# A change to a kernel

A Trainium2 kernel in raw Bass. Each change is traced through the code before it is run; then its result is given, and at the end why.

## The inputs

From the reference program:

~~~python
kernel_name = 'mk_xattn_seq_d4_seqx_r8_04a61a'
~~~

The reference program's inputs, by name, type and shape:

~~~text
x: float32 [16, 128, 256]
ctx_2048: float32 [16, 128, 256]
mask_Bx1x2048_bf1: bool [16, 1, 256]
mask_1x1xSxS2_fc1: float32 [1, 1, 128, 128]
mask_Bx1xSxS2_ff1: float32 [16, 1, 128, 128]
L0_xattn_ln1_scale: float32 [256]
L0_xattn_ln1_offset: float32 [256]
L0_xattn_wq1: float32 [256, 2048]
L0_xattn_bq1: float32 [2048]
L0_xattn_wk1: float32 [256, 2048]
L0_xattn_bk1: float32 [2048]
L0_xattn_wv1: float32 [256, 2048]
L0_xattn_bv1: float32 [2048]
L0_xattn_wo1: float32 [2048, 256]
L0_xattn_bo1: float32 [256]
L0_xattn_bias_k1: float32 [1, 1, 16, 128]
L0_xattn_bias_v1: float32 [1, 1, 16, 128]
L0_xattn_ln2_scale: float32 [256]
L0_xattn_ln2_offset: float32 [256]
L0_xattn_wq2: float32 [256, 2048]
L0_xattn_bq2: float32 [2048]
L0_xattn_wk2: float32 [256, 2048]
L0_xattn_bk2: float32 [2048]
L0_xattn_wv2: float32 [256, 2048]
L0_xattn_bv2: float32 [2048]
L0_xattn_wo2: float32 [2048, 256]
L0_xattn_bo2: float32 [256]
L0_xattn_bias_k2: float32 [1, 1, 16, 128]
L0_xattn_bias_v2: float32 [1, 1, 16, 128]
L0_xattn_ln_mlp_scale: float32 [256]
L0_xattn_ln_mlp_offset: float32 [256]
L0_xattn_w_fc1: float32 [256, 1024]
L0_xattn_b_fc1: float32 [1024]
L0_xattn_w_fc2: float32 [1024, 256]
L0_xattn_b_fc2: float32 [256]
L1_xattn_Wq: float32 [128, 128]
L1_xattn_bq: float32 [128]
L1_xattn_Wk: float32 [128, 128]
L1_xattn_bk: float32 [128]
L1_xattn_Wv: float32 [128, 128]
L1_xattn_bv: float32 [128]
L2_xattn_ln1_s: float32 [256]
L2_xattn_ln1_b: float32 [256]
L2_xattn_w_qkv: float32 [256, 768]
L2_xattn_b_qkv: float32 [768]
L2_xattn_w_ao: float32 [256, 256]
L2_xattn_b_ao: float32 [256]
L2_xattn_ln2_s: float32 [256]
L2_xattn_ln2_b: float32 [256]
L2_xattn_w_q: float32 [256, 256]
L2_xattn_b_q: float32 [256]
L2_xattn_w_kv: float32 [256, 512]
L2_xattn_b_kv: float32 [512]
L2_xattn_w_co: float32 [256, 256]
L2_xattn_b_co: float32 [256]
L2_xattn_ln3_s: float32 [256]
L2_xattn_ln3_b: float32 [256]
L2_xattn_w1: float32 [256, 1024]
L2_xattn_b1: float32 [1024]
L2_xattn_w2: float32 [1024, 256]
L2_xattn_b2: float32 [256]
L3_xattn_Wq: float32 [128, 128]
L3_xattn_Wk: float32 [128, 128]
L3_xattn_Wv: float32 [128, 128]
L3_xattn_Wo: float32 [128, 128]
L3_xattn_ln_q_g: float32 [128]
L3_xattn_ln_q_b: float32 [128]
L3_xattn_ln_kv_g: float32 [128]
L3_xattn_ln_kv_b: float32 [128]
L3_xattn_ffn_ln_g: float32 [128]
L3_xattn_ffn_ln_b: float32 [128]
L3_xattn_W1: float32 [128, 256]
L3_xattn_b1: float32 [256]
L3_xattn_W2: float32 [256, 128]
L3_xattn_b2: float32 [128]
~~~

## The kernel

This version passes the check below. Parts that the changes do not touch are left out, as marked.

~~~python
from contextlib import ExitStack
import numpy as np
import concourse.bass as bass
from concourse import mybir
from concourse.alu_op_type import AluOpType as ALU
F32 = mybir.dt.float32
F32R = mybir.dt.float32r
I32 = mybir.dt.int32
U8 = mybir.dt.uint8
ACT = mybir.ActivationFunctionType
X_AXIS = mybir.AxisListType.X
P = 128
B = 16
# ... lines 14 to 28 left out
ROUNDS = B // SLOTS
# ... lines 30 to 33 left out
PACK = 4
# ... lines 35 to 42 left out
class FeedForward:
    def __init__(self, sem):
        self.chain = sem("ff_chain")
        self.rows_normed = sem("ff_rows_normed")
        self.turned = sem("ff_turned")
        self.in_ready = sem("ff_in_ready")
        self.up_ready = sem("ff_up_ready")
        self.hidden_ready = sem("ff_hidden_ready")
        self.down_ready = sem("ff_down_ready")
        self.x_added = sem("ff_x_added")
class FeedForward3:
    def __init__(self, sem):
        self.chain = sem("ff3_chain")
        self.x_copied = sem("ff3_x_copied")
        self.turned = sem("ff3_turned")
# ... lines 58 to 61 left out
        self.hidden_ready = sem("ff3_hidden_ready")
        self.down_ready = sem("ff3_down_ready")
class Masked:
    def __init__(self, sem, name):
# ... lines 66 to 72 left out
        self.turned = sem(f"{name}_turned")
# ... lines 74 to 93 left out
        self.x_added = sem(f"{name}_x_added")
class Packed:
    def __init__(self, sem, name):
# ... lines 97 to 121 left out
        self.x_added = sem(f"{name}_x_added")
# ... lines 123 to 133 left out
def inverse_root(dve, chain, out, var, shifted, work):
    chain.link(dve.tensor_scalar(shifted, var, EPS, None, ALU.add))
    chain.link(dve.tensor_scalar(out.bitcast(I32), shifted.bitcast(I32), -0.5, 1597463007.0,
                                 ALU.mult, ALU.add))
    for _ in range(3):
        chain.link(dve.scalar_tensor_tensor(work, out, -0.5, out, ALU.mult, ALU.mult))
        chain.link(dve.tensor_tensor(work, work, shifted, ALU.mult))
        chain.link(dve.scalar_tensor_tensor(out, work, 1.5, out, ALU.add, ALU.mult))
def row_statistics(dve, chain, rows, stats, idle):
# ... lines 143 to 146 left out
    dve.sem_inc(idle, 1)
# ... lines 148 to 156 left out
def over_groups(engine, window):
# ... lines 158 to 160 left out
    with engine.Fori(0, PAIRS // 2 - 1) as i:
# ... lines 162 to 167 left out
def over_windows(engine, window):
    window(-1, 1, False, False, True, 0)
    window(0, 0, True, False, True, 0)
    with engine.Fori(0, B // SLOTS - 1) as i:
# ... lines 172 to 175 left out
def over_steps(engine, window):
# ... lines 177 to 179 left out
    with engine.Fori(0, B // SLOTS - 2) as i:
# ... lines 181 to 186 left out
def after(engine, sem, count):
    if not isinstance(count, int) or count > 0:
        engine.wait_ge(sem, count)
# ... lines 190 to 192 left out
def program(nc, t, out, outer):
    def sem(name):
        return outer.enter_context(nc.semaphore(name))
# ... lines 196 to 201 left out
    norm_rows = sbuf(outer, "norm_rows", [P, SLOTS, D])
# ... lines 203 to 213 left out
    b_up = sbuf(outer, "b_up", [P, 2, F0 // P])
# ... lines 215 to 309 left out
    idle = sem("idle")
# ... lines 311 to 344 left out
    x_added = sem("x_added")
    later_loaded = sem("later_loaded")
    weights2_loaded = sem("weights2_loaded")
# ... lines 348 to 362 left out
    n3.turned = sem("n3_turned")
# ... lines 364 to 386 left out
    small_loads += [(b_up[:, 0, :], column("L0_xattn_b_fc1")), (b_up[:, 1, :], column("L2_xattn_b1"))]
# ... lines 388 to 425 left out
    def _(pe):
# ... lines 427 to 441 left out
        def turn_normed(layer):
            with pe.Fori(0, ROUNDS) as i:
                r = ROUNDS * layer + i
# ... lines 445 to 450 left out
        def pairs(layer):
            pe.wait_ge(normed_low_ready, DC * ROUNDS * (layer + 1))
# ... lines 453 to 482 left out
            def window(g, k, pair, core, carry, following):
                gg = g + PAIRS * GROUPS * layer
                for b in range(GROUP):
# ... lines 486 to 501 left out
                            pe.wait_ge(probs_copied, ss - 1)
                        for h in range(2):
                            last = pe.transpose(wide_turned[:, h * P:(h + 1) * P], probs0[:, a, h, 0:P], ident[:, :])
                        last.then_inc(probs_turned, 1)
                    if following and b != 2:
                        project(gg + 1, k + 1, pair_number(layer, pair, k + 1), (0, 2, None, 5)[b])
                    if following and b == 2:
                        project(gg + 1, k + 1, pair_number(layer, pair, k + 1), 3)
                    if turns:
                        pe.wait_ge(probs_copied, ss)
                        pe.wait_ge(v_copied, 2 * gg + (b + 1) // 2)
                        if carry or layer or b >= 3:
                            pe.wait_ge(heads_split, ss - 2 + GROUP)
                        for h in range(2):
                            last = pe.matmul(wide_heads[a % 2][:, h * P:(h + 1) * P], v0[parity][:, a, h * P:(h + 1) * P],
                                             probs_t0[:, a, h, :], start=True, stop=True)
                        last.then_inc(heads_ready, 1)
                    if b >= 2 and core or b < 2 and carry:
                        a = (b - 2) % GROUP
                        slot = (k if b >= 2 else k - 1) // GROUPS % 2
                        pe.wait_ge(heads_split, ss - 1 + GROUP)
                        if a % 2 == 0 and (carry or layer):
                            pe.wait_ge(x_added, 2 * gg + b // 2 - 1 + ADD_CREDIT)
                        for h in range(2):
                            w = slice(h * D, (h + 1) * D)
                            last = product3(out_bank[:, a % 2 * D:(a % 2 + 1) * D], heads_high[:, h, a, :], heads_low[:, h, a, :],
                                            weights_high[slot][:, 3, w], weights_low[slot][:, 3, w], h == 0, h == 1)
                        if a % 2:
                            last.then_inc(out_ready, 1)
                    if following and b in (0, 2):
                        project(gg + 1, k + 1, pair_number(layer, pair, k + 1), (1, None, 4)[b])
# ... lines 533 to 547 stand in the diff
                        last = pe.matmul(bank[1 + f // 2][:, (f % 2) * D:(f % 2 + 1) * D], w_up[:, c, f * P:(f + 1) * P],
# ... lines 549 to 554 stand in the diff
                            pe.wait_ge(s.hidden_ready, F0 // P * r + f + 1)
# ... lines 556 to 561 stand in the diff
                    pe.wait_ge(s.k_low, 2 * b + j // (HN // 2) + 1)
                if j % PACK == 0:
                    pe.wait_ge(s.spread, PACKS * b + j // PACK + 1)
            if j >= 2 and core or j < 2 and carry:
                pe.wait_ge(s.exp_ready, HN * b + j - 1)
            if core:
                for unit in range(UNITS):
                    last = pe.matmul(score_bank[j % 2][:, unit * D:(unit + 1) * D], q_spread[u][:, j, unit * P:(unit + 1) * P],
                                     k_packed[u][:, j // PACK, :], start=True, stop=True)
                last.then_inc(s.scores, 1)
            if j >= 2 and core or j < 2 and carry:
                if carry or j >= 4:
                    pe.wait_ge(s.probs_copied, HN * b + j - 3)
                for c in range(UNITS):
                    for unit in range(UNITS):
                        last = pe.transpose(turn_bank[j % 2][:, (UNITS * c + unit) * P:(UNITS * c + unit + 1) * P],
                                            probs[j % 2][:, unit * D + c * P:unit * D + (c + 1) * P], ident[:, :])
                last.then_inc(s.probs_turned, 1)
            if j % PACK == 2 and (j > 2 and core or j == 2 and carry):
                g = (j - 2) // PACK - 1 if j > 2 else PACKS - 1
                v = vn[u] if j > 2 else vn[1 - u]
                if g == 0:
                    pe.wait_ge(s.v_ready, b + 1)
                pe.wait_ge(s.probs_copied, HN * b + j - 2)
                if carry or j > 6:
                    pe.wait_ge(s.sums_copied, PACKS * b + (j - 2) // PACK - 1)
                for c in range(UNITS):
                    for n in range(PACK):
                        last = pe.matmul(sum_bank[n * QUAD:(n + 1) * QUAD, 0:D], v[:, c, PACK * g + n, :],
                                         probs_t[(PACK * g + n) % 8][:, c * D:(c + 1) * D], start=c == 0, stop=c == UNITS - 1)
                last.then_inc(s.sums, 1)
# ... lines 593 to 612 left out
        def packed_sums_turned(s, b, core):
# ... lines 614 to 617 left out
            else:
                pe.wait_ge(s.x_added, b - 1)
# ... lines 620 to 623 left out
        def layer1():
# ... lines 625 to 633 left out
            def window(b, u, core, carry, following, turn):
                for j in range(HN if core or following else PACK * 2 + 2):
# ... lines 636 to 648 left out
                    if following and j == 12:
                        if carry:
                            pe.wait_ge(s.x_added, b)
# ... lines 652 to 658 left out
        def layer2(cross):
            s = n2
            pe.wait_ge(attention2_loaded, loads2_count)
            def window(b, u, core, carry, following, ahead, next_turn, ahead_turn):
                n = b + B * cross
                for j in range(STEPS):
                    g = STEPS * n + j
                    turns = j >= 2 and core or j < 2 and carry
                    if core:
# ... lines 668 to 670 left out
                        after(pe, s.masked, g - 1)
                        pe.matmul(score_bank[j % 2][:, :], qn[u][:, j // 2 * P:(j // 2 + 1) * P], km[u][:, j * BANK:(j + 1) * BANK],
                                  start=True, stop=True).then_inc(s.scores, 1)
                    if turns:
                        pe.wait_ge(s.exp_ready, g - 1)
                        after(pe, s.probs_copied, g - 2)
# ... lines 677 to 679 left out
                    if following and j == 0:
                        pe.wait_ge(s.in_ready, n + 2)
                        after(pe, s.qk_ready, n + 1)
# ... lines 683 to 694 left out
                    if carry and j == 2:
                        pe.wait_ge(s.sums_copied, STEPS * n)
                        after(pe, s.x_added, n - 1)
# ... lines 698 to 705 left out
                    if ahead and j == 3:
# ... lines 707 to 716 left out
                        last.then_inc(s.turned, 1)
                    if turns:
# ... lines 719 to 722 left out
                        after(pe, s.sums_copied, g - 3)
# ... lines 724 to 734 left out
        def layer3():
            s = n3
            pe.wait_ge(packed_ready, 2)
            def window(b, u, core, carry, following, turn):
                for j in range(HN if core or following else PACK * 2 + 2):
                    if core or carry:
                        packed_core(s, b, u, j, core, carry)
                    if following and j == 1:
# ... lines 743 to 748 left out
                        last.then_inc(s.turned, 1)
# ... lines 750 to 767 left out
                    if following and j == 12:
                        if carry:
                            pe.wait_ge(s.x_added, b)
# ... lines 771 to 777 left out
        def feed_forward3():
            s = ff3
            with pe.Fori(0, ROUNDS) as i:
                for u in range(SLOTS):
                    b = SLOTS * i + u
                    pe.wait_ge(s.x_copied, b + 1)
                    for n in range(2):
                        last = pe.transpose(bank[u][:, n * P:(n + 1) * P], placed[u][:, 0, n * P:(n + 1) * P], ident[:, :])
                    last.then_inc(s.turned, 1)
                for u in range(SLOTS):
                    b = SLOTS * i + u
                    pe.wait_ge(s.rows_normed, b + 1)
                    for n in range(2):
                        last = pe.transpose(bank[2 + u][:, n * P:(n + 1) * P], norm3[u][:, 0, n * P:(n + 1) * P], ident[:, :])
                    last.then_inc(s.turned_back, 1)
                for u in range(SLOTS):
                    b = SLOTS * i + u
                    pe.wait_ge(s.in_ready, b + 1)
                    for f in range(2):
                        last = pe.matmul(bank[4 + u][:, f * D:(f + 1) * D], w3_up[:, f * P:(f + 1) * P], ln_t3[u][:, 0, :],
                                         start=True, stop=True)
                    last.then_inc(s.up_ready, 1)
                for u in range(SLOTS):
                    b = SLOTS * i + u
                    pe.wait_ge(s.hidden_ready, 2 * (b + 1))
                    for f in range(2):
                        last = pe.matmul(bank[6 + u][:, 0:D], w3_down[:, f, :], hidden3[u][:, f, :], start=f == 0, stop=f == 1)
                    last.then_inc(s.down_ready, 1)
        turn_context()
        for layer in range(2):
            turn_normed(layer)
            pairs(layer)
        feed_forward(0, weights0_loaded)
# ... lines 811 to 817 stand in the diff
    def _(act):
        def split_context():
            for g in range(GROUPS):
                for c in range(DC):
                    act.wait_ge(rows_turned, DC * g + c + 1)
                    act.activation(ctx_high[:, c, g * TOK:(g + 1) * TOK], bank[2 * (g % 2) + c][:, :], ACT.Copy)\
                       .then_inc(ctx_high_ready, 1)
        def split_normed(layer):
            with act.Fori(0, ROUNDS) as i:
                for c in range(DC):
                    act.wait_ge(normed_ready, DC * (ROUNDS * layer + i) + c + 1)
                    act.sem_inc(idle, 1)
                    act.activation(normed_high[:, c, ds(i * SLOTS * P, SLOTS * P)], normed[:, c, :], ACT.Copy)\
                       .then_inc(normed_high_ready, 1)
        def pairs(layer):
            def copy_keys(gg, k, h):
                slot, n = k // GROUPS % 2, k % GROUPS
                keys = k0[k % 2]
                act.wait_ge(qk_ready, 4 * gg + 2 + h + 1)
                if n < 2:
                    act.activation(keys[:, h, :, P:P + 1], columns[slot][:, 2:3, h:h + 1].broadcast_to([P, GROUP, 1]), ACT.Copy)
                act.activation(keys[:, h, :, 0:P], project_bank[h][:, :].rearrange("p (b k) -> p b k", b=GROUP), ACT.Identity,
                               bias=columns[slot][:, 1, h:h + 1]).then_inc(k_copied, 1)
            def window(g, k, pair, core, carry, following):
                gg = g + PAIRS * GROUPS * layer
                for b in range(GROUP):
                    ss = GROUP * gg + b
                    turns = b > 0 and core or b == 0 and carry
                    a = (b - 1) % GROUP
                    if turns:
                        act.wait_ge(probs_turned, ss)
                        act.activation(probs_t0[:, a, :, :], wide_turned[:, 0:2 * P].rearrange("p (h q) -> p h q", h=2), ACT.Copy)\
                           .then_inc(probs_copied, 1)
                    if core:
                        act.wait_ge(max_ready, ss + 1)
                        for h in range(2):
                            last = act.activation(probs0[:, b, h, :], wide_scores[b % 2][:, h * KEYS0:(h + 1) * KEYS0], ACT.Exp,
                                                  bias=neg_max0[:, b, h:h + 1], accum_out=sums0[:, b, h:h + 1])
                        last.then_inc(exp_ready, 1)
                    if turns:
                        slot = (k if b else k - 1) // GROUPS % 2
                        act.wait_ge(heads_ready, ss)
                        for h in range(2):
                            last = act.activation(heads_high[:, h, a, :], wide_heads[a % 2][:, h * P:(h + 1) * P], ACT.Identity,
                                                  bias=columns[slot][:, 3, h:h + 1])
                        last.then_inc(heads_high_ready, 1)
                    if following and b in (1, 2):
                        copy_keys(gg + 1, k + 1, b - 1)
# ... lines 866 to 881 stand in the diff
                if j % PACK == 2 and (carry or j >= 10):
                    act.wait_ge(s.sums, PACKS * b + (j - 2) // PACK - 1)
                act.activation(probs_t[(j - 2) % 8][:, :], turn_bank[j % 2][:, :], ACT.Copy).then_inc(s.probs_copied, 1)
            if core:
                act.wait_ge(s.max_ready, HN * b + j + 1)
                for unit in range(UNITS):
                    part = slice(unit * D, (unit + 1) * D)
                    last = act.activation(probs[j % 2][:, part], score_bank[j % 2][:, part], ACT.Exp,
                                          bias=neg_max[j % 2][:, unit:unit + 1])
                last.then_inc(s.exp_ready, 1)
        def packed_high(s, b, u, j, at, q_bias, k_bias):
            n = b + 1
            for half in range(2):
                for name, projected, target, bias, ready in (("q", s.q_projected, q_packed[1 - u], q_bias, s.q_high),
                                                             ("k", s.k_projected, k_packed[1 - u], k_bias, s.k_high)):
                    if j == at[name] + half:
                        act.wait_ge(projected, 2 * n + half + 1)
                        if bias is None:
                            last = act.activation(target[:, 2 * half:2 * half + 2, :],
                                                  aux[2 * half][:, :].rearrange("p (g d) -> p g d", g=2), ACT.Copy)
                        else:
                            for k in range(2):
                                g = 2 * half + k
                                last = act.activation(target[:, g, :], aux[2 * half][:, k * D:(k + 1) * D], ACT.Identity,
                                                      bias=bias[:, g:g + 1])
                        last.then_inc(ready, 1)
        def layer1():
            s = n1
            act.wait_ge(packed_ready, 1)
            def window(b, u, core, carry, following, turn):
                for j in range(HN if core or following else PACK * 2 + 2):
# ... lines 913 to 917 left out
            act.wait_ge(s.x_added, B)
            act.activation(std_t[:, :, :], std_t[:, :, :], ACT.Sqrt).then_inc(std_ready, 1)
        def layer2(cross):
            s = n2
            norm = 3 + cross
            def window(b, u, core, carry, following, ahead, next_turn, ahead_turn):
                n = b + B * cross
                for j in range(STEPS):
                    g = STEPS * n + j
                    turns = j >= 2 and core or j < 2 and carry
                    if following and j == 1:
                        act.wait_ge(s.projected, n + 2)
                        for c in range(DC):
                            act.activation(qn[1 - u][:, c * P:(c + 1) * P], aux[1][:, c * P:(c + 1) * P], ACT.Identity,
                                           bias=b_q2[:, cross, c:c + 1], scale=SCALE2)
                        for c in range(DC):
                            last = act.activation(kn[1 - u][:, c * P:(c + 1) * P], aux[1][:, (DC + c) * P:(DC + c + 1) * P],
                                                  ACT.Identity, bias=b_qk2[:, cross, 1, c:c + 1])
                        last.then_inc(s.qk_ready, 1)
                    if turns:
                        act.wait_ge(s.probs_turned, g - 1)
                        after(act, s.sums, g - 3)
# ... lines 940 to 943 left out
                    if j >= 1 and core or j == 0 and carry:
                        act.wait_ge(s.max_ready, g)
                        k = (j - 1) % 2
                        for h in range(PACK):
                            part = slice(h * P, (h + 1) * P)
                            last = act.activation(probs[k][:, part], scores_masked[k][:, part], ACT.Exp, bias=neg_max[k][:, h:h + 1])
# ... lines 950 to 953 left out
                    if ahead and j == 3:
                        act.wait_ge(s.turned, n + 3)
                        for c in range(DC):
                            last = act.activation(rows_t[u][:, c, :], aux[0][:, c * P:(c + 1) * P], ACT.Identity,
                                                  bias=norm_offset[:, norm, c:c + 1], scale=norm_scale[:, norm, c:c + 1])
# ... lines 959 to 962 left out
        def layer3():
            s = n3
            def window(b, u, core, carry, following, turn):
                for j in range(HN if core or following else PACK * 2 + 2):
                    if core or carry:
                        packed_core(s, b, u, j, core, carry)
                    if following and j == 6:
                        act.wait_ge(s.turned_back, b + 2)
                        act.sem_inc(idle, 1)
                        act.activation(x[:, ds(b + 1, 1), :].rearrange("p a d -> p (a d)"), aux[0][:, 0:D], ACT.Identity,
                                       bias=ln3[:, 1:2], scale=ln3[:, 0:1])
                        act.activation(keys_in[:, :], aux[0][:, D:2 * D], ACT.Identity,
                                       bias=ln3[:, 3:4], scale=ln3[:, 2:3]).then_inc(s.in_ready, 1)
                    if carry and j == 8:
                        act.wait_ge(s.heads_turned, b)
                        act.activation(heads_t[0][:, :], aux[1][:, 0:D], ACT.Copy).then_inc(s.heads_copied, 1)
                    if following:
                        packed_high(s, b, u, j, dict(q=8, k=11), None, None)
            over_windows(act, window)
        def feed_forward3():
            s = ff3
            with act.Fori(0, ROUNDS) as i:
                for u in range(SLOTS):
                    act.wait_ge(s.turned_back, SLOTS * i + u + 1)
                    act.activation(ln_t3[u][:, 0, :], bank[2 + u][:, 0:D], ACT.Identity, bias=ln3[:, 5:6], scale=ln3[:, 4:5])\
                       .then_inc(s.in_ready, 1)
                for u in range(SLOTS):
                    act.wait_ge(s.up_ready, SLOTS * i + u + 1)
                    for f in range(2):
                        act.activation(hidden3[u][:, f, :], bank[4 + u][:, f * D:(f + 1) * D], ACT.Gelu, bias=b3_up[:, f:f + 1])\
                           .then_inc(s.hidden_ready, 1)
        split_context()
        for layer in range(2):
            split_normed(layer)
            pairs(layer)
        feed_forward(0, 2, ACT.Gelu)
# ... lines 999 to 1005 stand in the diff
    def _(dve):
        def spread_over(tile, shape, axis):
            return tile.unsqueeze(axis).broadcast_to(shape)
        def split_context():
            for g in range(GROUPS):
                tok = slice(g * TOK, (g + 1) * TOK)
                for c in range(DC):
                    dve.wait_ge(ctx_high_ready, DC * g + c + 1)
                    dve.tensor_tensor(ctx_low[:, c, tok], bank[2 * (g % 2) + c][:, :], ctx_high[:, c, tok].bitcast(F32),
                                      ALU.subtract).then_inc(ctx_low_ready, 1)
        def norm_two(chain, i, sem_ready):
            for u in range(SLOTS):
                chain.mark(dve.bn_stats(stats.sums[:, u, :], x[:, ds(SLOTS * i + u, 1), :].rearrange("p a d -> p (a d)")))
            chain.join()
            dve.sem_inc(idle, 1)
            for u in range(SLOTS):
                chain.mark(dve.bn_aggr(stats.mean_var[:, u, :], stats.sums[:, u, :]))
            chain.join()
            inverse_root(dve, chain, stats.rstd[:, 0:SLOTS], stats.mean_var[:, 0:SLOTS, 1], stats.shifted[:, 0:SLOTS],
                         stats.work[:, 0:SLOTS])
            for u in range(SLOTS):
                dve.tensor_scalar(norm_rows[:, u, :], x[:, ds(SLOTS * i + u, 1), :].rearrange("p a d -> p (a d)"),
                                  stats.mean_var[:, u, 0:1], stats.rstd[:, u:u + 1], ALU.subtract, ALU.mult)\
                   .then_inc(sem_ready, 1)
        NORM_TWO = 2 * SLOTS + 11
        def add_row_bias(chain, i, bias):
            both = x[:, ds(SLOTS * i, SLOTS), :]
            chain.mark(dve.tensor_tensor(both, both, row_bias[:, bias:bias + 1, :].broadcast_to([P, SLOTS, D]), ALU.add))
        def norm_and_split(layer):
            with dve.Fori(0, ROUNDS) as i:
                r = ROUNDS * layer + i
# ... lines 1037 to 1042 left out
                for c in range(DC):
                    dve.tensor_scalar(normed[:, c, :], bank[4][:, c * D:(c + 1) * D], norm_scale[:, layer, c:c + 1],
                                      norm_offset[:, layer, c:c + 1], ALU.mult, ALU.add).then_inc(normed_ready, 1)
# ... lines 1046 to 1049 left out
            dve.wait_ge(split_chain, (NORM_TWO + 1) * ROUNDS * (layer + 1))
        def pairs(layer):
            def copy_queries(gg, k, h):
                slot = k // GROUPS % 2
                dve.wait_ge(qk_ready, 4 * gg + h + 1)
                dve.tensor_scalar(q0[k % 2][:, h, :], project_bank[h][:, :], columns[slot][:, 0, h:h + 1], SCALE0, ALU.add, ALU.mult)\
                   .then_inc(q_copied, 1)
            def copy_values(gg, k, half):
                slot = k // GROUPS % 2
                dve.wait_ge(v_ready, 2 * gg + half + 1)
                dve.tensor_tensor(v0[k % 2][:, 2 * half:2 * half + 2, :], project_bank[half][:, :].rearrange("p (b d) -> p b d", b=2),
                                  value_bias[slot][:, :, :].broadcast_to([P, 2, D]), ALU.add).then_inc(v_copied, 1)
            def window(g, k, pair, core, carry, following):
                gg = g + PAIRS * GROUPS * layer
                for b in range(GROUP):
# ... lines 1065 to 1070 left out
                        dve.wait_ge(exp_ready, ss + 1)
                        chain.link(dve.reciprocal(inverse0[:, b, :], sums0[:, b, :]))
                        for h in range(2):
                            last = dve.tensor_scalar(probs0[:, b, h, 0:P], probs0[:, b, h, 0:P], inverse0[:, b, h:h + 1], None,
                                                     ALU.mult)
                        last.then_inc(probs_ready, 1)
                    if following and b == 0:
                        copy_queries(gg + 1, k + 1, 0)
                    if following and b == 3:
                        copy_values(gg + 1, k + 1, 1)
                    if b > 0 and core or b == 0 and carry:
                        a, slot = (b - 1) % GROUP, (k if b else k - 1) // GROUPS % 2
                        dve.wait_ge(heads_high_ready, ss)
                        for h in range(2):
                            last = dve.scalar_tensor_tensor(heads_low[:, h, a, :], wide_heads[a % 2][:, h * P:(h + 1) * P],
                                                            columns[slot][:, 3, h:h + 1], heads_high[:, h, a, :].bitcast(F32),
                                                            ALU.add, ALU.subtract)
                        last.then_inc(heads_split, 1)
                    if b == 3 and core or b == 1 and carry:
                        done = 2 * gg + b // 2
                        n, half = (k if b == 3 else k - 1) % GROUPS, 1 - b // 2
                        rows = x[:, GROUP * n + 2 * half:GROUP * n + 2 * half + 2, :]
                        dve.wait_ge(out_ready, done)
                        dve.wait_ge(x_added, done - 8 + ADD_CREDIT)
                        dve.tensor_tensor(rows, rows, out_bank[:, :].rearrange("p (b d) -> p b d", b=2), ALU.add).then_inc(x_added, 1)
                    if following and b == 0:
                        copy_queries(gg + 1, k + 1, 1)
                    if following and b == 2:
                        copy_values(gg + 1, k + 1, 0)
            over_groups(dve, window)
            dve.wait_ge(x_added, 8 * PAIRS * (layer + 1) + ADD_CREDIT)
# ... lines 1102 to 1119 stand in the diff
                                             ALU.mult))
                chain.mark(dve.tensor_copy(wk_packed[:, :, part, :], keys.rearrange("p (g r) -> p g r", g=PACKS)))
        def weighted(w, target, sums):
            return dve.tensor_tensor(target.rearrange("p (h e) -> p h e", h=HN), sums,
                                     inverse[:, w % 2, :].unsqueeze(2).broadcast_to([P, HN, sums.shape[2]]), ALU.mult)
        def packed_core(s, b, u, j, core, carry):
            if core:
                dve.wait_ge(s.scores, HN * b + j + 1)
                dve.tensor_reduce(neg_max[j % 2][:, 0:UNITS], score_bank[j % 2][:, :].rearrange("p (a k) -> p a k", a=UNITS),
                                  X_AXIS, ALU.max, negate=True).then_inc(s.max_ready, 1)
            if j % PACK == 3 and (j > 3 and core or j == 3 and carry):
                g = (j - 3) // PACK - 1 if j > 3 else PACKS - 1
                dve.wait_ge(s.sums, PACKS * b + (j - 3) // PACK)
                dve.tensor_copy(sums_copy[:, g, :], sum_bank[:, 0:D]).then_inc(s.sums_copied, 1)
        def packed_low(s, b, u, j, at, q_bias, k_bias):
            n = b + 1
            for half in range(2):
                for name, high, target, bias, quad, ready in (("q", s.q_high, q_packed[1 - u], q_bias, 2, s.q_low),
                                                              ("k", s.k_high, k_packed[1 - u], k_bias, 1, s.k_low)):
                    if j == at[name] + half:
                        dve.wait_ge(high, 2 * n + half + 1)
                        rows = slice(quad * QUAD, (quad + 1) * QUAD)
                        packs = slice(2 * half, 2 * half + 2)
                        full = aux[2 * half][rows, :].rearrange("p (g d) -> p g d", g=2)
                        if bias is None:
                            last = dve.tensor_tensor(target[rows, packs, :], full, target[rows, packs, :].bitcast(F32), ALU.subtract)
                        else:
                            for k in range(2):
                                g = 2 * half + k
                                last = dve.scalar_tensor_tensor(target[rows, g, :], full[:, k, :], bias[rows, g:g + 1],
                                                                target[rows, g, :].bitcast(F32), ALU.add, ALU.subtract)
                        last.then_inc(ready, 1)
        def layer1():
# ... lines 1153 to 1161 left out
            chain.mark(dve.tensor_scalar(self_mask[:, 1, :], self_mask[:, 0, :], NEG_BIG, -NEG_BIG, ALU.mult, ALU.add))
# ... lines 1163 to 1165 left out
            chain.link(dve.tensor_reduce(valid[:, :], mask_rows[:, :, :], X_AXIS, ALU.add))
# ... lines 1167 to 1173 left out
            chain.link(dve.tensor_reduce(part_of_head[:, :], head_of_8[:, 0:3 * PACK].rearrange("p (a h) -> p h a", a=3),
                                         X_AXIS, ALU.add))
            dve.sem_inc(packed_ready, 1)
            KEYS, VALUES, HEADS = 4, 6, 9
            def keys_of(b, u, turn, j):
# ... lines 1179 to 1183 left out
                if j == 0:
                    dve.wait_ge((s.loaded0, s.loaded1)[1 - u], 16 * (turn + 1))
                    chain.link(dve.tensor_tensor(scratch1[:, :], source, mask, ALU.mult))
                    chain.link(dve.tensor_reduce(key_mean[:, :], scratch1[:, :], X_AXIS, ALU.add))
# ... lines 1188 to 1190 left out
                else:
                    dve.tensor_scalar(keys_in[:, :], scratch1[:, :], key_mean[:, 0:1], None, ALU.add).then_inc(s.in_ready, 1)
            def values_of(b, u):
# ... lines 1194 to 1198 left out
                chain.link(dve.tensor_tensor(v, aux[1][:, 0:D].rearrange("p (c d) -> p c d", c=2),
                                             bv1[:, :, :].broadcast_to([P, 2, P]), ALU.add))
# ... lines 1201 to 1223 left out
            def window(b, u, core, carry, following, turn):
                for j in range(HN if core or following else PACK * 2 + 2):
                    if core or carry:
                        packed_core(s, b, u, j, core, carry)
                    if following and j < 3:
                        if core and j == 0:
                            dve.wait_ge(s.v_ready, b + 1)
                        keys_of(b, u, turn, j)
                    if carry and j in (5, 6):
                        moments(b, j - 5)
                    if carry and j == 8:
# ... lines 1235 to 1238 left out
                        dve.tensor_scalar(std_t[:, ds(b - 1, 1), :].rearrange("p a d -> p (a d)"), aux[1][:, D:2 * D], 0.0, None,
                                          ALU.max).then_inc(s.x_added, 1)
# ... lines 1241 to 1246 left out
            dve.wait_ge(s.x_added, B)
# ... lines 1248 to 1250 left out
            for half in range(2):
                part = slice(half * B // 2, (half + 1) * B // 2)
                chain.link(dve.tensor_tensor(hidden[:, :, :], x[:, part, :], x[:, part, :], ALU.mult))
                chain.link(dve.tensor_reduce(var[:, part], hidden[:, :, :], X_AXIS, ALU.add))
            chain.link(dve.tensor_reduce(mean, x[:, :, :], X_AXIS, ALU.add))
# ... lines 1256 to 1266 left out
            chain.link(dve.tensor_tensor(x[:, :, :], x[:, :, :], mean_t[:, :, :], ALU.add))
            chain.link(dve.tensor_tensor(x[:, :, :], x[:, :, :], mask_rows[:, :, :], ALU.mult))
        def layer2(cross):
# ... lines 1270 to 1276 left out
            def norm_row(n, b, u, j):
                chain = Chain(dve, s.norm_chain, NORM * n)
                row = x[:, ds(b, 1), :].rearrange("p a d -> p (a d)")
                if j == 0:
                    chain.mark(dve.bn_stats(stats.sums[:, 0, :], row))
                    chain.join()
                    dve.sem_inc(idle, 1)
# ... lines 1284 to 1288 left out
                elif j == 2:
# ... lines 1290 to 1293 left out
                    chain.link(dve.tensor_tensor(row, row, row_bias[:, 3 + cross, :], ALU.add))
            def window(b, u, core, carry, following, ahead, next_turn, ahead_turn):
                n = b + B * cross
                mask = cross_mask[u] if cross else self_mask
                for j in range(STEPS):
# ... lines 1299 to 1304 left out
                    if core:
                        wide = [P, PACK, P]
                        after(dve, s.exp_ready, g - 1)
# ... lines 1308 to 1313 left out
                    if following and j == 2:
                        dve.wait_ge(s.values, n + 2)
                        after(dve, s.sums, STEPS * n)
                        dve.tensor_tensor(vn[1 - u][:, 0, :, 0:16], aux[0][:, 0:D].rearrange("p (h e) -> p h e", h=HN),
                                          b_v2[:, cross, :].rearrange("p (h e) -> p h e", h=HN), ALU.add).then_inc(s.v_ready, 1)
# ... lines 1319 to 1323 left out
                    if following and cross and j == 3:
                        dve.wait_ge(s.mask_loaded[1 - u], 16 * (next_turn + 1))
                        Chain(dve, s.mask_chain, b + 1).link(
                            dve.tensor_scalar(cross_mask[1 - u][:, 1, :], cross_mask[1 - u][:, 0, :], NEG_BIG, -NEG_BIG,
                                              ALU.mult, ALU.add))
                    if carry and j == 3:
                        dve.wait_ge(s.result, n)
                        row = x[:, ds(b - 1, 1), :].rearrange("p a d -> p (a d)")
                        dve.tensor_tensor(row, row, aux[2][:, D:2 * D], ALU.add).then_inc(s.x_added, 1)
            over_steps(dve, window)
            dve.wait_ge(s.x_added, B * (1 + cross))
        def norm_columns(chain, tiles, outs, sem_ready):
            row_statistics(dve, chain, tiles, stats, idle)
# ... lines 1337 to 1342 left out
        def layer3():
# ... lines 1344 to 1352 left out
            dve.sem_inc(packed_ready, 1)
# ... lines 1354 to 1356 left out
            def prepare(b, u, turn, j, core):
                n = b + 1
                chain = Chain(dve, s.prep_chain, PREP * n)
                if j == 0:
# ... lines 1361 to 1363 left out
                    chain.mark(dve.tensor_tensor(placed_packed[:, 0, :], x[:, ds(n, 1), :].rearrange("p a d -> p (a d)"),
                                                 positions[:, :], ALU.add))
                    dve.wait_ge((s.loaded0, s.loaded1)[1 - u], 16 * (turn + 1))
                    dve.tensor_tensor(placed_packed[:, 1, :], cn[1 - u][:, :], positions[:, :], ALU.add).then_inc(s.placed, 1)
                elif j == 2:
                    chain.steps = 1
                    dve.wait_ge(s.turned, n + 1)
# ... lines 1371 to 1373 left out
                    dve.sem_inc(idle, 1)
# ... lines 1375 to 1388 left out
            def window(b, u, core, carry, following, turn):
                for j in range(HN if core or following else PACK * 2 + 3):
                    if core or carry:
                        packed_core(s, b, u, j, core, carry)
                    if following:
                        prepare(b, u, turn, j, core)
# ... lines 1395 to 1402 left out
                    if carry and j == 10:
                        dve.wait_ge(s.result, b)
                        row = x[:, ds(b - 1, 1), :].rearrange("p a d -> p (a d)")
                        dve.tensor_tensor(row, row, aux[1][:, D:2 * D], ALU.add).then_inc(s.x_added, 1)
# ... lines 1407 to 1412 left out
            over_windows(dve, window)
            dve.wait_ge(s.x_added, B)
        def feed_forward3():
            s = ff3
            steps = SLOTS * (statistics_steps(2) + 1)
            with dve.Fori(0, ROUNDS) as i:
                chain = Chain(dve, s.chain, steps * i)
                for u in range(SLOTS):
                    dve.tensor_scalar(placed[u][:, 0, :], x[:, ds(SLOTS * i + u, 1), :].rearrange("p a d -> p (a d)"), 1.0, None,
                                      ALU.mult).then_inc(s.x_copied, 1)
                for u in range(SLOTS):
                    dve.wait_ge(s.turned, SLOTS * i + u + 1)
                    norm_columns(chain, [bank[u][:, k * P:(k + 1) * P] for k in range(2)],
                                 [norm3[u][:, 0, k * P:(k + 1) * P] for k in range(2)], s.rows_normed)
                    dve.wait_ge(s.rows_normed, SLOTS * i + u + 1)
                for u in range(SLOTS):
                    dve.wait_ge(s.down_ready, SLOTS * i + u + 1)
                    dve.wait_ge(out_stored[u], 16 * (i + 1))
                    dve.scalar_tensor_tensor(result[u][:, :], bank[6 + u][:, 0:D], b3_down[:, 0:1], placed[u][:, 0, :],
                                             ALU.add, ALU.add).then_inc(result_ready, 1)
                dve.wait_ge(result_ready, SLOTS * (i + 1))
            assert chain.steps == steps, (chain.steps, steps)
        dve.sem_inc(x_added, ADD_CREDIT)
        dve.sem_inc(heads_split, GROUP)
        split_context()
        dve.wait_ge(x_loaded, 16 * GROUPS)
        dve.wait_ge(small_loaded, small_count)
        for layer in range(2):
            norm_and_split(layer)
            pairs(layer)
        feed_forward(0, 2)
# ... lines 1444 to 1450 stand in the diff
    def _(pool):
        def copy(target, source):
            source, target = (a.rearrange("p a b -> p (a b)") if len(a.shape) == 3 else a for a in (source, target))
            return pool.tensor_tensor(target, source, zero[:, :].broadcast_to([P, source.shape[1]]), ALU.add)
        chain = Chain(pool, ident_ready)
        chain.link(pool.memset(zero[:, :], 0.0))
        chain.link(pool.memset(ident[:, :], 0.0))
        chain.link(pool.affine_select(out=ident[:, :], in_=ident[:, :], compare_op=ALU.not_equal, fill=1.0, base=0,
                                      pattern=[[-1, P]], channel_multiplier=1))
        pool.sem_inc(weights_split, 1)
        steps = 9
        for layer in range(2):
            with pool.Fori(0, PAIRS // 2) as i:
                for slot in range(2):
                    p = PAIRS * layer + 2 * i + slot
                    chain = Chain(pool, split_steps, steps * p)
                    wh, wl = weights_high[slot], weights_low[slot]
                    pool.wait_ge(pair_loaded, 16 * PAIR_LOADS * (p + 1))
                    pool.wait_ge(x_added, 8 * (p - 1) + ADD_CREDIT)
                    chain.mark(copy(columns[slot][:, :, :], pair_columns[:, :, :]))
                    for kind in range(4):
                        chain.link(copy(wh[:, kind, :], pair_weights[:, kind, :]))
                        chain.mark(pool.tensor_tensor(wl[:, kind, :], pair_weights[:, kind, :], wh[:, kind, :].bitcast(F32),
                                                      ALU.subtract))
                    chain.join()
                    pool.tensor_tensor(value_bias[slot][:, 0, :], pair_rows[:, 0, :], pair_rows[:, 1, :], ALU.subtract)\
                        .then_inc(weights_split, 1)
        pool.wait_ge(x_added, 8 * 2 * PAIRS + ADD_CREDIT)
        for size, target in ((8, head_of_8), (16, head_of_16)):
            n = P // size
# ... lines 1481 to 1486 left out
        pool.sem_inc(heads_known, 3)
        def spread_queries(s):
            with pool.Fori(0, ROUNDS) as i:
# ... lines 1490 to 1498 left out
        def layer2(cross):
            s = n2
            def window(b, u, core, carry, following, ahead, next_turn, ahead_turn):
# ... lines 1502 to 1504 left out
                def spread(m):
                    c, first = m // 2, PACK * m % 8
                    pool.tensor_tensor(km[1 - u][:, m * BANK:(m + 1) * BANK].rearrange("p (h k) -> p h k", h=PACK),
                                       kn[1 - u][:, c * P:(c + 1) * P].unsqueeze(1).broadcast_to(wide),
                                       head_of_16[:, first:first + PACK].unsqueeze(2).broadcast_to(wide), ALU.mult)\
                        .then_inc(s.spread, 1)
                for j in range(STEPS):
                    if core:
                        pool.wait_ge(s.masked, STEPS * n + j + 1)
                        scores = scores_masked[j % 2][:, :].rearrange("p (h k) -> p h k", h=PACK)
                        pool.tensor_tensor(scores, scores, mask[:, 1:2, :].broadcast_to(wide), ALU.add).then_inc(s.mask_added, 1)
# ... lines 1516 to 1529 left out
    def _(sp):
# ... lines 1531 to 1550 left out
        for u in range(SLOTS):
            sp.sem_inc(out_stored[u], 16)
# ... lines 1553 to 1563 left out
        for layer in range(2):
            with sp.Fori(0, PAIRS) as q:
# ... lines 1566 to 1569 left out
        sp.wait_ge(x_added, 8 * 2 * PAIRS + ADD_CREDIT)
# ... lines 1571 to 1575 left out
        def load_contexts(s, free):
            for u in range(SLOTS):
                load_rows((s.loaded0, s.loaded1)[u], u, u)
            with sp.Fori(1, ROUNDS) as i:
# ... lines 1580 to 1582 left out
        def load_masked():
# ... lines 1584 to 1589 left out
            with sp.Fori(1, ROUNDS) as i:
                for u in range(SLOTS):
                    last = B + SLOTS * (i - 1) + u + 1
                    sp.wait_ge(n2.turned, last)
# ... lines 1594 to 1597 left out
        sp.dma_start(w_up[:, :, :], rows("L2_xattn_w1")).then_inc(weights2_loaded, 16)
        sp.dma_start(w_down[:, :, :], rows("L2_xattn_w2")).then_inc(weights2_loaded, 16)
        sp.wait_ge(n1.x_added, B)
        for target, source in loads2:
            sp.dma_start(target, source).then_inc(attention2_loaded, 16)
        sp.wait_ge(n2.x_added, 1)
        load_masked()
        sp.wait_ge(n2.x_added, 2 * B)
        load_contexts(n3, n3.placed)
        with sp.Fori(0, ROUNDS) as i:
# ... lines 1608 to 1611 left out
        for u in range(SLOTS):
            sp.wait_ge(out_stored[u], 16 * (ROUNDS + 1))
# ... lines 1614 to 1637 left out
~~~

## The check

Each version is built for the chip and then run in the instruction-level simulator with its race detector on. The run must end, and the outputs must be finite and agree with the reference within bounds. A version can fail by a data race, a semaphore race, a deadlock, NaN or inf, wrong values, a read of memory that it has not written, or a refusal by the build. The simulator fills memory that was never written with NaN and refuses most reads of bytes that still belong to an earlier tile.

## Change 1, to the kernel above

~~~diff
--- before.py
+++ after.py
@@ -533,15 +533,14 @@
             over_groups(pe, window)
         def feed_forward(which, weights_loaded):
             s = ff
-            pe.wait_ge(weights_loaded, 32)
-            with pe.Fori(0, ROUNDS) as i:
-                r = i + ROUNDS * (which == 2)
+            def turn(r):
                 pe.wait_ge(s.rows_normed, SLOTS * (r + 1))
                 for c in range(DC):
                     for u in range(SLOTS):
                         last = pe.transpose(bank[0][:, (SLOTS * c + u) * P:(SLOTS * c + u + 1) * P],
                                             norm_rows[:, u, c * P:(c + 1) * P], ident[:, :])
                 last.then_inc(s.turned, 1)
+            def products(r, more):
                 pe.wait_ge(s.in_ready, DC * (r + 1))
                 for f in range(F0 // P):
                     for c in range(DC):
@@ -549,6 +548,9 @@
                                          hidden_in[:, c, :], start=c == 0, stop=c == DC - 1)
                     if f % 2:
                         last.then_inc(s.up_ready, 1)
+                if more:
+                    turn(r + 1)
+                after(pe, s.x_added, r)
                 for u in range(SLOTS):
                     for f in range(F0 // P):
                         if u == 0:
@@ -556,6 +558,13 @@
                         last = pe.matmul(bank[5][:, u * D:(u + 1) * D], hidden[:, f, u * P:(u + 1) * P],
                                          w_down[:, f, :], start=f == 0, stop=f == F0 // P - 1)
                 last.then_inc(s.down_ready, 1)
+            first = ROUNDS * which
+            turn(first)
+            pe.wait_ge(weights_loaded, 32)
+            products(first, True)
+            with pe.Fori(1, ROUNDS - 1) as i:
+                products(first + i, True)
+            products(first + ROUNDS - 1, False)
         def packed_core(s, b, u, j, core, carry):
             if core:
                 if j % (HN // 2) == 0:
@@ -811,7 +820,7 @@
         layer1()
         layer2(0)
         layer2(1)
-        feed_forward(2, weights2_loaded)
+        feed_forward(1, weights2_loaded)
         layer3()
         feed_forward3()
     @block.scalar
@@ -866,16 +875,23 @@
             over_groups(act, window)
         def feed_forward(which, norm, function):
             s = ff
-            with act.Fori(0, ROUNDS) as i:
-                r = i + ROUNDS * (which == 2)
+            def scale(r):
                 act.wait_ge(s.turned, r + 1)
                 for c in range(DC):
                     act.activation(hidden_in[:, c, :], bank[0][:, c * D:(c + 1) * D], ACT.Identity, bias=norm_offset[:, norm, c:c + 1],
                                    scale=norm_scale[:, norm, c:c + 1]).then_inc(s.in_ready, 1)
+            def gelus(r, more):
                 for f in range(F0 // P):
                     act.wait_ge(s.up_ready, F0 // P // 2 * r + f // 2 + 1)
                     act.activation(hidden[:, f, :], bank[1 + f // 2][:, (f % 2) * D:(f % 2 + 1) * D], function,
-                                   bias=b_up[:, which // 2, f:f + 1]).then_inc(s.hidden_ready, 1)
+                                   bias=b_up[:, which, f:f + 1]).then_inc(s.hidden_ready, 1)
+                if more:
+                    scale(r + 1)
+            first = ROUNDS * which
+            scale(first)
+            with act.Fori(0, ROUNDS - 1) as i:
+                gelus(first + i, True)
+            gelus(first + ROUNDS - 1, False)
         def packed_core(s, b, u, j, core, carry):
             if j >= 2 and core or j < 2 and carry:
                 act.wait_ge(s.probs_turned, HN * b + j - 1)
@@ -999,7 +1015,7 @@
         layer1()
         layer2(0)
         layer2(1)
-        feed_forward(2, 5, ACT.Gelu_apprx_tanh)
+        feed_forward(1, 5, ACT.Gelu_apprx_tanh)
         layer3()
         feed_forward3()
     @block.vector
@@ -1102,18 +1118,25 @@
         def feed_forward(which, bias):
             s = ff
             steps = NORM_TWO + 1
-            with dve.Fori(0, ROUNDS) as i:
-                r = i + ROUNDS * (which == 2)
+            first = ROUNDS * which
+            def norm(i):
+                r = first + i
                 chain = Chain(dve, s.chain, steps * r)
                 norm_two(chain, i, s.rows_normed)
                 dve.wait_ge(s.rows_normed, SLOTS * (r + 1))
                 add_row_bias(chain, i, bias)
-                dve.wait_ge(s.down_ready, r + 1)
                 chain.join()
+            def add(i):
+                dve.wait_ge(s.down_ready, first + i + 1)
                 both = x[:, ds(SLOTS * i, SLOTS), :]
                 dve.tensor_tensor(both, both, bank[5][:, :].rearrange("p (u d) -> p u d", u=SLOTS), ALU.add)\
                    .then_inc(s.x_added, 1)
-            dve.wait_ge(s.x_added, ROUNDS * (1 + which // 2))
+            norm(0)
+            with dve.Fori(0, ROUNDS - 1) as i:
+                norm(i + 1)
+                add(i)
+            add(ROUNDS - 1)
+            dve.wait_ge(s.x_added, first + ROUNDS)
         def pack_weights(chain, queries, keys):
             for part in range(PACK):
                 chain.mark(dve.tensor_scalar(wq_packed[:, :, part, :], queries.rearrange("p (g r) -> p g r", g=PACKS), SCALE1, None,
@@ -1444,7 +1467,7 @@
         layer1()
         layer2(0)
         layer2(1)
-        feed_forward(2, 5)
+        feed_forward(1, 5)
         layer3()
         feed_forward3()
     @block.gpsimd
~~~

### Trace

1. The diff, hunk by hunk.
 - PE `feed_forward`: split into `turn(r)` (reads `norm_rows`, writes `bank[0]`, increments `turned`) and `products(r, more)` (writes banks 1 upward and `bank[5]`). `turn(r + 1)` sits between the up and down products. `after(pe, s.x_added, r)` is added, and the weights wait moves behind the first `turn`.
 - PE call: `which` goes from 2 to 1.
 - ACT: split into `scale` (`bank[0]` to `hidden_in`) and `gelus` (up banks to `hidden`), with `scale(r + 1)` after the gelus of r. The `b_up` index becomes `which`.
 - ACT call: 2 to 1.
 - DVE: split into `norm(i)` (`stats`, `norm_rows`, row bias on `x`) and `add(i)` (`bank[5]` into `x`), with `norm(i + 1)` before `add(i)`. The `down_ready` wait moves from the norm half to the add half.
 - DVE call: 2 to 1.

2. Trip counts. `ROUNDS = B // SLOTS`, and B is 16. The `SLOTS` constant is unprinted, but `bank[5][:, u * D:(u + 1) * D]` and `stats` use it consistently. Two slots give 8 rounds, and the argument holds for other values. PE runs products for first, then `Fori(1, ROUNDS - 1)` gives 1..6, then 7: eight. Turns are 0, then 1..7: eight. ACT: scale 0, the loop 0..6 does gelus 0..6 and scale 1..7, then gelus 7. DVE: norm 0, the loop gives norm 1..7 and add 0..6, then add 7. All match.

3. Numbering. Formerly r = i + ROUNDS for which == 2; now first = ROUNDS * 1 = 8, the same. The bias index was `which // 2` = 1, now 1. The final wait `first + ROUNDS` is 8, then 16, as before. The first call has which = 0 and first = 0. Closed.

4. Could the new order deadlock? DVE norm(0) brings `rows_normed` to 2, and norm(1) brings it to 4 without waiting for PE. PE turn(0) needs 2, and ACT scale(0) needs `turned` 1. PE up(0) needs `in_ready` DC. PE turn(1) needs `rows_normed` 4, which is supplied before add(0). PE down(0) needs `hidden_ready`, which ACT gives after `up_ready`. DVE add(0) needs `down_ready` 1. A middle trip r = 3: PE turn(4) needs `rows_normed` 10, given by norm(4), which DVE runs after add(2) and before add(3). add(2) needs down(2), already issued by PE. PE down(3) needs `x_added` 3, given by add(2). The last: down(7) needs `x_added` 7, given by add(6). No cycle.

5. `bank[0]`: does turn(r + 1) overwrite what ACT scale(r) still reads? `pe.wait_ge(s.in_ready, DC * (r + 1))` opens products(r), and each scale activation increments `in_ready`. Closed by that wait.

6. `hidden_in`: scale(r + 1) writes it after gelus(r), whose last wait is on the last `up_ready` of round r. PE matmuls start and complete in program order per the Trainium skill's TensorE page, so all up products of r have read it. Closed.

7. Up banks and `hidden`: down(r) with u == 0 waits for every `hidden_ready` of r before up(r + 1) overwrites those banks. Gelus(r + 1) wait for `up_ready` of r + 1, whose matmuls follow down(r) on PE, so `hidden` has been read. Closed.

8. `bank[5]`: down(r) overwrites it after add(r - 1) has read it. `after(pe, s.x_added, r)` needs r adds, counted over both calls: r = 0 is skipped, r = 1 needs 1, r = 8 needs 8. Closed. Without this wait the bank would be exposed.

9. `norm_rows`: it is `[P, SLOTS, D]`, holding one round only. The writer is `dve.tensor_scalar(norm_rows[:, u, :], ...)` in `norm_two`; the reader is `pe.transpose(..., norm_rows[:, u, c * P:(c + 1) * P], ...)`. Which wait keeps the next norm from overwriting rows not yet transposed? Formerly `dve.wait_ge(s.down_ready, r + 1)` stood within each trip before the next norm, and down(r) follows turn(r). That wait is now in `add`.

10. Steady state of the same hazard. In trip i >= 1, norm(i + 1) comes after add(i - 1), which waits for `down_ready` first + i. That increment is on the last down product of round i - 1. PE issued turn(i) before those products (`if more: turn(r + 1)`), so turn(i) has completed and its rows are free. For i = 3: norm(4) after down(2), which is after turn(3). Safe, and also for the last, norm(7) after down(5) and turn(6).

11. The first trip. norm(0) waits `rows_normed` >= 2, DVE's own increments, then does `add_row_bias` and `chain.join()`. Then i = 0: norm(1) runs before add(0). Its waits are the `Chain` on `s.chain`, marked by DVE instructions; `sem_inc(idle, 1)` is an increment, not a wait. No wait on `turned`, `in_ready` or `down_ready` lies between the `norm_rows` writes of round 0 and those of round 1. PE turn(0) was merely released by `rows_normed` 2 and has no increment that DVE waits on before it rewrites both slots. The write after read is unordered.

12. Does another edge cover it? Nothing makes turn(0) be issued by the time DVE reaches norm(1). The fifteen chained DVE steps give PE time, but time is no order, and the engines synchronise only through semaphores, as the Trainium skill's architecture page states. The same gap recurs in the second call, where norm(0) and norm(1) again run back to back.

13. Remaining DVE places. The chain base is steps * r with 2 + 2 + 11 = 15 steps and 1 for the row bias, making `NORM_TWO + 1` = 16; `add` marks nothing, so the counts agree. `stats` rewriting follows the wait on `rows_normed` in the previous norm. add(i) touches `x` rows of round i while norm(i + 1) touches round i + 1, so they are disjoint; add(i) follows norm(i)'s bias add by its join. `rows_normed` has a single incrementing engine, and an early rise to 4 only satisfies PE's wait for 2 sooner than needed, with no ambiguous incrementer. Operands are the same kinds as before, so no new legality question arises.

14. Weighing: counts, banks and progress hold. The one fault is `norm_rows` in the first trip of each call: DVE's round 1 write against PE's round 0 transposes, with no semaphore path. A race detector working on ordering should report it in the first feed-forward; wrong values would need unlucky timing and come behind it. The forecast is a data race on `norm_rows`.

Verdict before the run: it fails with a data race (chance of passing: 5 in 100).

### Result

The version failed with a data race.

~~~text
RaceCondition: Single-core race (core 0)
WRITE(norm_rows) without proper synchronization with prior op READ(norm_rows) which is PE instruction #6241, but this WRITE is only synchronized with PE instructions through #6240.
Prior Instruction I-4941 :  PE Matmult wait:S[ff_rows_normed]>=2 out=[dt.float32@bank0_set:[[512, 128], [1, 128]]] in=[dt.float32@ident_set:[[128, 128], [1, 128]], dt.float32@norm_rows_set:[[512, 128], [1, 128]]] start_tensor_calc=True stop_tensor_calc=True is_transpose=True tile_size=(128, 128) tile_position=(0, 0) 
Current Instruction I-14304 : DVE TensorScalarPtr wait:S[ff_chain]>=R[DVE_tmp_14301] out=[dt.float32@norm_rows_set:[[512, 128], [1, 256]]] in=[dt.float32@x_set:R[DVE_tmp_14238][[4096, 128], [1, 256]], dt.float32@mean_var_set:[[8, 128], [1, 1]], dt.float32@rstd_set:[[4, 128], [1, 1]]] op0=AluOpType.subtract reverse0=False op1=AluOpType.mult reverse1=False apply_transpose=False is_tensor_scalar_addr=False is_scalar_tensor_tensor=False is_tensor_tensor_scan=False negate_second_output=False  update:S[ff_rows_normed]++1
~~~

## Trying a fix

Step 11 found it: I-4941, the PE transpose waiting `ff_rows_normed` >= 2 (PE #6241), against I-14304, the DVE `norm_rows` write ordered only through #6240. The repair can make DVE wait for the earlier turn; a wait inside `norm` covers both calls.

~~~diff
--- before.py
+++ after.py
@@ -1123,4 +1123,5 @@
                 r = first + i
                 chain = Chain(dve, s.chain, steps * r)
+                after(dve, s.turned, r)
                 norm_two(chain, i, s.rows_normed)
                 dve.wait_ge(s.rows_normed, SLOTS * (r + 1))
~~~

Round r now rewrites `norm_rows` only after `turned` reaches r, which the last transpose of round r - 1 gives. Count 0 is skipped, and count 8 is already met at the second call. Turn(0) needs only `rows_normed` 2, and what later turns need of DVE, norms and adds, DVE issued before the waiting norm, so no cycle arises. The remaining risk is a second fault in left-out lines; it seems small. Chance of passing: 91 in 100.

The patched version passed the check.

The run passed, so the wait leaves no race on `norm_rows` that the detector reports, and no second fault came to light in the left-out lines. That holds for the simulator only, as the patched version was not run on a chip. The patch cures the fault. It gives up only the overlap of `norm(1)` with `turn(0)` in each call; later trips already had this order. The wait could also stand just before the `norm_rows` writes inside `norm_two`, if `norm_two` were handed the count `r`, which its arguments do not carry; no run tested this.

## Why change 1 failed

The rule, from the Trainium skill's architecture page, is that engines synchronise only through semaphores and unsynchronised concurrent access to the same memory is a real hazard. Before the change, `dve.wait_ge(s.down_ready, r + 1)` stood ahead of the next norm and also proved the transposes done. A chip is exposed: if PE lags, `turn(0)` would read round 1 rows (not run).

The trace in hindsight. The forecast was right. Step 11 decided it, by listing the waits between the two `norm_rows` writes at i = 0 and finding none on PE. Step 9 had named the lost protection, and step 10 rightly limited the gap to the first trip. The counts hold on recount: 2 + 2 + 11 = 15, plus 1 for the row bias. One reason in step 13 is wrong: a rise of `rows_normed` to 4 cannot meet PE's wait for 2 any sooner, since that wait is met at 2. The two later increments are safe for the wait because DVE waits for count 2 before it makes them, so they are ordered after the increments that the wait counts; the rows they announce are the ones that race. The message's strides settle the unprinted `SLOTS` of step 2: a `norm_rows` partition step of 512 with 256 elements per slot gives 2, hence 8 rounds. The patched version's pass bears out steps 4 to 8 on deadlock and banks, for the simulator. The second-call gap in step 12 was not reported separately; the same added wait covers it, as `turned` 9 before `norm(1)`.

To carry over. When a loop is software-pipelined so that the next round's producer runs before the current round's consumer wait, check each single-round buffer in the first trip separately. The wait that protects later trips may not have run yet.
